# A change to a kernel

A Trainium2 kernel in raw Bass. Each change is traced through the code before it is run; then its result is given, and at the end why.

## The inputs

From the reference program:

~~~python
kernel_name = 'mk_seq_preln_d1_jaxref_r8_3b5cac'
_drawn_inputs = setup_inputs
def setup_inputs(seed: int=0):
    np.random.seed(seed)
    _w = jnp.asarray
    def _L0_attn_setup():
        import jax, jax.numpy as jnp
        import numpy as np
        B, T, C, H = (2, 256, 128, 16)
        D = C // H
        def _alibi_slopes(n_heads):
            return 2.0 ** (-(8.0 / n_heads) * jnp.arange(1, n_heads + 1, dtype=jnp.float32))
        key = jax.random.key(seed)
        k1, k2, k3 = jax.random.split(key, 3)
        return {'x': jax.random.normal(k1, (B, T, C), dtype=jnp.float32), 'w_attn': jax.random.normal(k2, (C, 3 * C), dtype=jnp.float32) * 0.02, 'b_attn': jnp.zeros((3 * C,), dtype=jnp.float32), 'w_proj': jax.random.normal(k3, (C, C), dtype=jnp.float32) * 0.02, 'b_proj': jnp.zeros((C,), dtype=jnp.float32)}
    _L0_attn_in = _L0_attn_setup()
    def _L0_ffn_setup():
        import jax, jax.numpy as jnp
        import numpy as np
        TEMPERATURE = 0.5
        CAPACITY_FACTOR = 1.25
        TOP_K = 1
        key = jax.random.key(seed)
        ks = jax.random.split(key, 5)
        B, S, D, H, E = (4, 256, 128, 256, 8)
        s = 0.02
        return {'x': jax.random.normal(ks[0], (B, S, D), jnp.float32), 'gate_w': jax.random.normal(ks[1], (E, D), jnp.float32) * s, 'gate_b': jnp.zeros((E,), jnp.float32), 'rms_w': jnp.ones((E,), jnp.float32), 'w1': jax.random.normal(ks[2], (E, D, H), jnp.float32) * s, 'b1': jnp.zeros((E, H), jnp.float32), 'w2': jax.random.normal(ks[3], (E, H, D), jnp.float32) * s, 'b2': jnp.zeros((E, D), jnp.float32)}
    _L0_ffn_in = _L0_ffn_setup()
    _d = {'L0_attn_x': _L0_attn_in['x'], 'L0_attn_w_attn': _L0_attn_in['w_attn'], 'L0_attn_b_attn': _L0_attn_in['b_attn'], 'L0_attn_w_proj': _L0_attn_in['w_proj'], 'L0_attn_b_proj': _L0_attn_in['b_proj'], 'L0_ffn_gate_w': _L0_ffn_in['gate_w'], 'L0_ffn_gate_b': _L0_ffn_in['gate_b'], 'L0_ffn_rms_w': _L0_ffn_in['rms_w'], 'L0_ffn_w1': _L0_ffn_in['w1'], 'L0_ffn_b1': _L0_ffn_in['b1'], 'L0_ffn_w2': _L0_ffn_in['w2'], 'L0_ffn_b2': _L0_ffn_in['b2']}
    _x0 = _d['L0_attn_x']
    _d['L0_attn_x'] = jax.random.normal(jax.random.fold_in(jax.random.key(seed), 1), (4, 512, 128), dtype=_x0.dtype)
    del _x0
    return _d
def setup_inputs(seed=0):
    import zlib
    import numpy as np
    out = dict(_drawn_inputs(seed))
    spreads = {'L0_attn_b_attn': (0.0, 0.392),
     'L0_attn_b_proj': (0.0, 0.1),
     'L0_ffn_gate_b': (0.0, 0.8),
     'L0_ffn_rms_w': (1.0, 0.6),
     'L0_ffn_b1': (0.0, 0.1),
     'L0_ffn_b2': (0.0, 0.1)}
    factors = {'L0_attn_w_attn': 4.022, 'L0_ffn_gate_w': 8.0}
    for name, (base, spread) in spreads.items():
        noise = np.random.default_rng([zlib.crc32(name.encode()), seed]).standard_normal(out[name].shape)
        drawn = base * np.exp(spread * noise) if base else spread * noise
        out[name] = jnp.asarray(drawn.astype(out[name].dtype))
    for name, factor in factors.items():
        out[name] = (out[name] * factor).astype(out[name].dtype)
    return out
~~~

## The kernel

This version passes the check below. Parts that the changes do not touch are left out, as marked.

~~~python
from contextlib import ExitStack
import concourse.bass as bass
from concourse import mybir
ALU = mybir.AluOpType
ACT = mybir.ActivationFunctionType
AX = mybir.AxisListType
F32 = mybir.dt.float32
F32R = mybir.dt.float32r
BF16 = mybir.dt.bfloat16
I32 = mybir.dt.int32
P = 128
QUADS = 4
QR = P // QUADS
TERMS = 3
MASKED = -3.0e38
MASKED_SCORE = -1.0e30
EPS_LN = 1e-5
EPS_F32 = 1.1920929e-07
EPS_GATE = 1e-6
RSQRT_GUESS = 0x5F3759DF
KINDS = 3
C_IDENT, C_MASK, C_KEY, C_QUERY = 0, 128, 640, 1152
def block_kernel(nc, x, w_attn, w_proj, w1, w2, columns, rows, consts, out):
    B, T, C = x.shape
    H = 16
    D = C // H
    NT = w2.shape[1]
    E = (columns.shape[1] - NT - 2) // 2
    TB = T // P
    SETS = H // QUADS
    KMAX = TERMS * D + 2
    KEXP = KMAX + 2
    UNITS = KINDS * QUADS
    CHUNKS = [(1, 0, 5), (2, 5, 10), (3, 10, 16)]
    HB = 8
    STACK_LOADS = 16 * 2 * TERMS * QUADS
    assert C == P and T == 512 and D == 8 and NT == 16
    MAX_BLOCKS = [[3], [2, 0], [1]]
    KEY_BLOCKS = [[0], [1, 3], [2]]
    KIND_AT = [0, 512, 1024]
    PCOLS = 1280
    with ExitStack() as ctx:
        def sb(name, shape, dt=F32):
            return ctx.enter_context(nc.sbuf_tensor(name, shape, dt))
        def bank(name):
            return ctx.enter_context(nc.psum_tensor(name, [P, 512], F32))
        def sem(name):
            return ctx.enter_context(nc.semaphore(name))
        cst = sb("cst", [P, C_QUERY + SETS])
        ident = cst[:, C_IDENT:C_IDENT + P]
        zeros = sb("zeros", [P, T])
# ... lines 52 to 54 left out
        w_attn_hi = sb("w_attn_hi", [P, 3 * C], F32R)
        w_attn_lo = sb("w_attn_lo", [P, 3 * C], F32R)
        w_proj_sb = sb("w_proj_sb", [P, C])
        w1_sb = sb("w1_sb", [P, NT * P])
        w1_hi = sb("w1_hi", [P, NT * P], F32R)
        w1_lo = sb("w1_lo", [P, NT * P], F32R)
        w2_sb = sb("w2_sb", [P, NT, C])
# ... lines 62 to 82 left out
        q_full = sb("q_full", [P, T])
        k_full = sb("k_full", [P, T])
        q_hi = sb("q_hi", [P, T], F32R)
        q_lo = sb("q_lo", [P, T], F32R)
        k_hi = sb("k_hi", [P, T], F32R)
        k_lo = sb("k_lo", [P, T], F32R)
        q_stack = [sb(f"q_stack{i}", [P, SETS, T], F32R) for i in range(2)]
        k_stack = [sb(f"k_stack{i}", [P, SETS, T], F32R) for i in range(2)]
        v_ones = [sb(f"v_ones{i}", [P, TB, SETS, QUADS, QR]) for i in range(2)]
        row_max = sb("row_max", [P, 2, TB * QUADS])
        unused = sb("unused", [P, 2, T])
        m_hi = sb("m_hi", [TB * QUADS, P], F32R)
        m_lo = sb("m_lo", [TB * QUADS, P], F32R)
        probs = sb("probs", [P, 2, QUADS, PCOLS])
# ... lines 97 to 99 left out
        yT = sb("yT", [P, T])
        x_res = sb("x_res", [P, TB, C])
        xb_res = sb("xb_res", [P, TB, C])
        x2 = sb("x2", [P, TB, C])
        stats2 = sb("stats2", [P, TB, 6])
        mv2 = sb("mv2", [P, TB, 2])
        rstd2 = sb("rstd2", [P, TB])
# ... lines 107 to 109 left out
        lg = sb("lg", [P, TB, E])
        lg2 = sb("lg2", [P, TB, E])
        lge = sb("lge", [P, TB, E])
        rt = sb("rt", [P, 6, TB])
        hidden = sb("hidden", [P, HB, T])
        ffn_T = sb("ffn_T", [P, T])
        result = sb("result", [P, TB, C])
        v_ring = [bank("v_ring0"), bank("v_ring1")]
        e_ring = [bank("e_ring0"), bank("e_ring1")]
# ... lines 119 to 126 left out
        w1_loaded = sem("w1_loaded")
        w2_loaded = sem("w2_loaded")
        xres_loaded = sem("xres_loaded")
        stack_loaded = sem("stack_loaded")
        m_loaded = sem("m_loaded")
        stored = sem("stored")
        wa_split = sem("wa_split")
        w1_split = sem("w1_split")
        v_const = sem("v_const")
        zeros_set = sem("zeros_set")
        mask_ready = sem("mask_ready")
        stack_const = sem("stack_const")
        v_filled = sem("v_filled")
        v_freed = sem("v_freed")
        e_filled = sem("e_filled")
# ... lines 142 to 144 left out
        dve_step = sem("dve_step")
        xn_ready = sem("xn_ready")
        xT_ready = sem("xT_ready")
        qk_ready = sem("qk_ready")
        qk_split = sem("qk_split")
        pool_step = sem("pool_step")
        v_ready = sem("v_ready")
        proj_in_read = sem("proj_in_read")
        set_scored = sem("set_scored")
# ... lines 154 to 160 left out
        z_ready = sem("z_ready")
# ... lines 162 to 168 left out
        result_ready = sem("result_ready")
        x_view = x.rearrange("b (n p) c -> b p n c", p=P)
        out_view = out.rearrange("b (n p) c -> b p n c", p=P)
        def next_set(b, s):
            return (b, s + 1) if s < SETS - 1 else (b + 1, 0)
        def chunk(b, s):
            for step, lo, hi in CHUNKS:
                if b >= 1 and s == step:
                    return range(lo, hi)
            return range(0)
        block = ctx.enter_context(nc.Block())
        @block.sync
        def _(sp):
            def load_x(b):
                if b >= 1:
                    sp.wait_ge(xn_ready, b)
                sp.dma_start(x_in[:], x_view[b]).then_inc(x_loaded, 16)
            def load_residual(b):
                if b >= 1:
                    sp.wait_ge(xb_ready, b)
                sp.dma_start(x_res[:], x_view[b]).then_inc(xres_loaded, 16)
            def load_stacks(b):
                if b < 2:
                    sp.wait_ge(stack_const, 2 * SETS * (b + 1))
                else:
                    sp.wait_ge(set_scored, SETS * (b - 1))
                for parts, dst, terms in ((q_hi, q_lo), q_stack[b % 2], (0, 0, 1)), ((k_hi, k_lo), k_stack[b % 2], (0, 1, 0)):
                    for part in (0, 1):
                        sp.wait_ge(qk_split, 4 * b + (1 + part if parts[0] is q_hi else 3 + part))
                        for g in range(TERMS):
                            if terms[g] != part:
                                continue
                            for q in range(QUADS):
                                sp.dma_start(dst[QR * q + g * D:QR * q + (g + 1) * D, :, :].bitcast(F32),
                                             parts[part][QR * q:QR * (q + 1), :].bitcast(F32)).then_inc(stack_loaded, 16)
            def load_max(b, s):
                sp.wait_ge(m_ready, SETS * b + s + 1)
                for r, part in ((KMAX, m_hi), (KMAX + 1, m_lo)):
                    sp.dma_start(q_stack[b % 2][r::QR, s, :].bitcast(F32), part[:].bitcast(F32)).then_inc(m_loaded, 16)
            def store(b):
                sp.wait_ge(result_ready, b + 1)
                sp.dma_start(out_view[b], result[:]).then_inc(stored, 16)
# ... lines 211 to 213 left out
            sp.dma_start(cols_sb[:], columns).then_inc(rows_loaded, 16)
            sp.dma_start(rows_sb[:], rows.to_broadcast([P, rows.shape[1]])).then_inc(rows_loaded, 16)
            sp.dma_start(w1_sb[:], w1).then_inc(w1_loaded, 16)
            load_stacks(0)
            sp.dma_start(w_proj_sb[:], w_proj).then_inc(wp_loaded, 16)
            sp.dma_start(w2_sb[:], w2).then_inc(w2_loaded, 16)
            load_residual(0)
            load_x(1)
            for b in range(B):
                for s in range(SETS):
                    load_max(b, s)
                    if s == 0 and b >= 1:
                        load_residual(b)
                        if b >= 2:
                            store(b - 2)
                        if b + 1 < B:
                            load_x(b + 1)
                    if s == 2 and b + 1 < B:
                        load_stacks(b + 1)
            store(B - 2)
            store(B - 1)
            sp.wait_ge(stored, 16 * B)
        @block.gpsimd
        def _(pool):
            def split(src, hi, lo, done, step):
                pool.tensor_copy(hi, src).then_inc(done, 1)
                pool.wait_ge(done, step + 1)
                pool.tensor_tensor(lo, src, hi.bitcast(F32), ALU.subtract).then_inc(done, 1)
            def split_qk(b):
                for n, (full, hi, lo) in enumerate(((q_full, q_hi, q_lo), (k_full, k_hi, k_lo))):
                    pool.wait_ge(qk_ready, 2 * b + n + 1)
                    if b >= 1 and n == 0:
                        pool.wait_ge(stack_loaded, STACK_LOADS * b)
                    split(full[:], hi[:], lo[:], qk_split, 4 * b + 2 * n)
            pool.memset(zeros[:], 0.0).then_inc(zeros_set, 1)
            pool.wait_ge(zeros_set, 1)
            pool.affine_select(out=ident_bf[:], in_=zeros[:, 0:P], compare_op=ALU.not_equal, fill=1.0, base=0,
                               pattern=[[1, P]], channel_multiplier=-1).then_inc(mask_ready, 1)
            pool.affine_select(out=score_mask[:], in_=zeros[:, 0:P], compare_op=ALU.is_ge, fill=MASKED_SCORE, base=0,
                               pattern=[[1, P]], channel_multiplier=-1).then_inc(mask_ready, 1)
            pool.wait_ge(wa_loaded, 16)
            split(w_attn_sb[:], w_attn_hi[:], w_attn_lo[:], wa_split, 0)
            pool.memset(v_ones[0][:], 0.0).then_inc(pool_step, 1)
            pool.wait_ge(pool_step, 1)
            for e in range(2):
                pool.memset(v_ones[0][:].rearrange("p n (s e) q i -> p (n s) e q i", e=2)[:, :, e, :, 16 + 8 * e:24 + 8 * e],
# ... lines 260 to 284 left out
        def _(act):
# ... lines 286 to 299 left out
            def gelu_tile(b, m):
                n = NT * b + m
                act.wait_ge(g_filled, n + 1)
                if b == 0 and m == 0:
                    act.wait_ge(rows_loaded, 32)
                if n >= HB:
                    act.wait_ge(ffn2_done, n - HB + 1)
                act.activation(hidden[:, n % HB, :], g_ring[n % 2][:], ACT.Gelu,
                               bias=b1_cols[:, m:m + 1]).then_inc(g_freed, 1)
            def evacuate_ffn(b):
                act.wait_ge(ffn2_done, NT * (b + 1))
                if b >= 1:
                    act.wait_ge(result_ready, b)
                act.activation(ffn_T[:], ffn_bank[:], ACT.Identity, bias=b2_sum[:, 0:1]).then_inc(ffn_evacuated, 1)
            def gate_exponentials(b):
                act.wait_ge(gate_in, b + 1)
                act.activation(lge[:], lg2[:], ACT.Exp, scale=2.0).then_inc(gate_exp, 1)
            act.wait_ge(zeros_set, 1)
            act.wait_ge(cst_loaded, 16)
            for i in range(2):
                for s in range(SETS):
                    act.activation(q_stack[i][:, s, :], zeros[:], ACT.Identity,
                                   bias=cst[:, C_QUERY + s:C_QUERY + s + 1]).then_inc(stack_const, 1)
                    act.activation(k_stack[i][:, s, :], cst[:, C_KEY:C_KEY + T], ACT.Copy).then_inc(stack_const, 1)
            for b in range(B):
                for s in range(SETS):
                    if s == 0 and b >= 2:
                        evacuate_ffn(b - 2)
                    for m in chunk(b, s):
                        gelu_tile(b - 1, m)
                    for kind in range(KINDS):
                        for q in range(QUADS):
                            exp_unit(b, s, kind, q)
                    if s == 0 and b >= 1:
                        gate_exponentials(b - 1)
                    if s % 2 == 1:
                        evacuate_pv(b, s // 2)
            evacuate_ffn(B - 2)
            gate_exponentials(B - 1)
            for m in range(NT):
                gelu_tile(B - 1, m)
            evacuate_ffn(B - 1)
        @block.tensor
        def _(pe):
            uses = [0]
            def v_bank():
                n = uses[0]
                uses[0] += 1
                if n >= 2:
                    pe.wait_ge(v_freed, n - 1)
                return v_ring[n % 2]
# ... lines 351 to 358 left out
            def transpose_x(b):
                pe.wait_ge(xn_ready, b + 1)
                if b == 0:
                    pe.wait_ge(cst_loaded, 16)
                dst = v_bank()
                for n in range(TB):
                    last = pe.transpose(dst[:, n * P:(n + 1) * P], xn[:, n, :], ident)
                last.then_inc(v_filled, 1)
            def project_qk(b, part):
                if part == 0:
                    pe.wait_ge(xT_ready, b + 1)
                    if b == 0:
                        pe.wait_ge(wa_split, 2)
                cols = slice(part * C, (part + 1) * C)
                dst = v_bank()
                split_product(dst[:], (w_attn_hi[:, cols], w_attn_lo[:, cols]), (xT_hi[:], xT_lo[:])).then_inc(v_filled, 1)
            def project_v(b):
                cols = slice(2 * C, 3 * C)
                dst = v_bank()
                for n in range(TB):
                    tok = slice(n * P, (n + 1) * P)
                    last = split_product(dst[:, tok], (xT_hi[:, tok], xT_lo[:, tok]), (w_attn_hi[:, cols], w_attn_lo[:, cols]))
                last.then_inc(v_filled, 1)
            def max_pair(b, s, k):
                if b == B:
                    return
                if k == 0:
                    pe.wait_ge(stack_loaded, STACK_LOADS * (b + 1))
                for q in (2 * (k // KINDS), 2 * (k // KINDS) + 1):
                    rows = slice(QR * q, QR * q + KMAX)
                    dst = v_bank()
                    at = 0
                    for n in MAX_BLOCKS[k % KINDS]:
                        last = pe.matmul(dst[:, at:at + P * (n + 1)], q_stack[b % 2][rows, s, n * P:(n + 1) * P],
                                         k_stack[b % 2][rows, s, 0:P * (n + 1)], start=True, stop=True,
                                         tile_position=(QR * q, 0))
                        at += P * (n + 1)
                    last.then_inc(v_filled, 1)
            def transpose_max(b, s):
                n = SETS * b + s
                pe.wait_ge(max_ready, n + 1)
                dst = v_bank()
                pe.transpose(dst[0:TB * QUADS, 0:P], row_max[:, n % 2, :], ident).then_inc(v_filled, 1)
            def exp_pair(b, s, k):
# ... lines 403 to 408 left out
                for q in (2 * (k % 2), 2 * (k % 2) + 1):
                    unit = UNITS * n + QUADS * kind + q
                    if unit >= 2:
                        pe.wait_ge(e_freed, unit - 1)
                    rows = slice(QR * q, QR * q + KEXP)
                    at = 0
                    for j in KEY_BLOCKS[kind]:
                        pe.matmul(e_ring[unit % 2][:, at:at + P * (TB - j)], k_stack[b % 2][rows, s, j * P:(j + 1) * P],
                                  q_stack[b % 2][rows, s, j * P:T], start=(at == 0), stop=False,
                                  tile_position=(QR * q, 0), skip_group_check=True)
                        at += P * (TB - j)
                for q in (2 * (k % 2), 2 * (k % 2) + 1):
                    unit = UNITS * n + QUADS * kind + q
                    blocks = len(KEY_BLOCKS[kind])
                    dst = e_ring[unit % 2][:].rearrange("p (a t) -> p a t", t=P)[:, 0::3, :][:, 0:blocks, :]
                    pe.matmul(dst, ident_bf[:], score_mask[:].unsqueeze(1).to_broadcast([P, blocks, P]),
# ... lines 425 to 450 left out
            def transpose_y(b, half):
                pe.wait_ge(pv_evacuated, 2 * b + half + 1)
                dst = v_bank()
                for n in range(TB):
                    last = pe.transpose(dst[:, n * P:(n + 1) * P], y_raw[:, half, n * P:(n + 1) * P], ident)
                last.then_inc(v_filled, 1)
# ... lines 457 to 471 left out
            def transpose_z(b):
                pe.wait_ge(z_ready, b + 1)
                dst = v_bank()
                for n in range(TB):
                    last = pe.transpose(dst[:, n * P:(n + 1) * P], z[:, n, :], ident)
                last.then_inc(v_filled, 1)
# ... lines 478 to 503 left out
            def transpose_ffn(b):
                pe.wait_ge(ffn_evacuated, b + 1)
                dst = v_bank()
                for n in range(TB):
                    last = pe.transpose(dst[:, n * P:(n + 1) * P], ffn_T[:, n * P:(n + 1) * P], ident)
                last.then_inc(v_filled, 1)
            def side(b, s, k):
                if s == 0 and b >= 1:
                    if k == 0 and b >= 2:
                        transpose_ffn(b - 2)
                    if k == 0:
                        transpose_y(b - 1, 0)
                        transpose_y(b - 1, 1)
# ... lines 517 to 521 left out
                        transpose_z(b - 1)
                    if k == 6:
                        logits(b - 1)
                if s == 1 and b + 1 < B:
                    if k == 2:
                        transpose_x(b + 1)
                    if k == 4:
                        project_qk(b + 1, 0)
                    if k == 5:
                        project_qk(b + 1, 1)
                    if k == 7:
                        project_v(b + 1)
                tiles = chunk(b, s)
                if k <= 1:
                    for m in tiles[3 * k:3 * k + 3]:
                        ffn1(b - 1, m)
                elif 3 <= k:
                    for m in tiles[k - 3:k - 2]:
                        ffn2(b - 1, m)
            transpose_x(0)
            project_qk(0, 0)
            project_qk(0, 1)
            project_v(0)
            for k in range(2 * KINDS):
                max_pair(0, 0, k)
            for b in range(B):
                for s in range(SETS):
                    transpose_max(b, s)
                    for k in range(9):
                        side(b, s, k)
                        if k < 2 * KINDS:
# ... lines 553 to 556 left out
                            pv(b, s, 0)
                        if k == 7:
                            pv(b, s, 1)
                    pv(b, s, 2)
            transpose_ffn(B - 2)
            transpose_y(B - 1, 0)
            transpose_y(B - 1, 1)
            transpose_y_norm(B - 1)
            project_y(B - 1)
            transpose_z(B - 1)
            logits(B - 1)
            for m in range(NT + 2):
                if m < NT:
                    ffn1(B - 1, m)
                if m >= 2:
                    ffn2(B - 1, m - 2)
            transpose_ffn(B - 1)
        @block.vector
        def _(dve):
            uses = [0]
            steps = [0]
            def v_bank():
                uses[0] += 1
                dve.wait_ge(v_filled, uses[0])
                return v_ring[(uses[0] - 1) % 2]
            def settle(ins):
                steps[0] += 1
                ins.then_inc(dve_step, 1)
                dve.wait_ge(dve_step, steps[0])
            def split(src, hi, lo, freed, ready):
                settle(dve.tensor_copy(hi, src))
                settle(dve.tensor_tensor(lo, src, hi.bitcast(F32), ALU.subtract))
                dve.sem_inc(freed, 1)
                dve.sem_inc(ready, 1)
# ... lines 591 to 610 left out
            def normalise_x(b):
                dve.wait_ge(x_loaded, 16 * (b + 1))
                if b >= 1:
                    dve.wait_ge(xT_ready, b)
                layernorm(x_in, stats1, mv1, rstd1, xn, xn_ready)
            def take_xT(b):
                bank_ = v_bank()
                split(bank_[:], xT_hi[:], xT_lo[:], v_freed, xT_ready)
            def take_q(b):
                bank_ = v_bank()
                if b == 0:
                    dve.wait_ge(rows_loaded, 32)
                else:
                    dve.wait_ge(qk_split, 4 * b)
                settle(dve.tensor_scalar(q_full[:], bank_[:], bq, float(D) ** -0.5, ALU.add, ALU.mult))
                dve.sem_inc(v_freed, 1)
                dve.sem_inc(qk_ready, 1)
            def take_k(b):
                bank_ = v_bank()
                settle(dve.tensor_scalar(k_full[:], bank_[:], bk, None, ALU.add))
                dve.sem_inc(v_freed, 1)
                dve.sem_inc(qk_ready, 1)
            def take_v(b):
                bank_ = v_bank()
                if b < 2:
# ... lines 636 to 690 left out
            def take_attention(b):
                bank_ = v_bank()
                dve.wait_ge(xb_ready, b + 1)
                settle(dve.tensor_tensor(x2[:], bank_[:].rearrange("p (n c) -> p n c", n=TB), xb_res[:], ALU.add))
                dve.sem_inc(v_freed, 1)
                dve.sem_inc(x2_ready, 1)
                layernorm(x2, stats2, mv2, rstd2, z, z_ready)
            def take_zT(b):
                bank_ = v_bank()
                if b >= 1:
                    dve.wait_ge(g_filled, NT * b)
                split(bank_[:], zT_hi[:], zT_lo[:], v_freed, zT_ready)
# ... lines 703 to 717 left out
            def take_gates(b):
                dve.wait_ge(gate_exp, b + 1)
                settle(dve.tensor_reduce(rt[:, 0, :], lge[:], AX.X, ALU.add))
                settle(dve.reciprocal(rt[:, 1, :], rt[:, 0, :]))
                settle(dve.tensor_scalar(rt[:, 2, :], rt[:, 1, :], EPS_GATE, None, ALU.add))
                settle(dve.reciprocal(rt[:, 3, :], rt[:, 2, :]))
                settle(dve.tensor_tensor(rt[:, 5, :], rt[:, 1, :], rt[:, 3, :], ALU.mult))
            def take_ffn(b):
                bank_ = v_bank()
                if b >= 1:
                    dve.wait_ge(stored, 16 * b)
                for n in range(TB):
                    ins = dve.scalar_tensor_tensor(out=result[:, n, :], in0=bank_[:, n * P:(n + 1) * P],
                                                   scalar=rt[:, 5, n:n + 1], in1=x2[:, n, :],
                                                   op0=ALU.mult, op1=ALU.add)
                settle(ins)
                dve.sem_inc(v_freed, 1)
                dve.sem_inc(result_ready, 1)
            def side(b, s, k):
                if s == 0 and b >= 1:
                    if k == 0 and b >= 2:
                        take_ffn(b - 2)
                    if k == 0:
                        take_y(b - 1, 0)
                        take_y(b - 1, 1)
# ... lines 743 to 747 left out
                        take_zT(b - 1)
                    if k == 6:
                        take_logits(b - 1)
                if s == 1 and b >= 1 and k == 0:
                    take_gates(b - 1)
                if s == 1 and b + 1 < B:
                    if k == 0:
                        normalise_x(b + 1)
                    if k == 2:
                        take_xT(b + 1)
                    if k == 4:
# ... lines 759 to 762 left out
                        take_v(b + 1)
                if b == 0 and s == 2 and k == 0:
                    settle(dve.tensor_reduce(b2_sum[:], b2_cols, AX.X, ALU.add))
            normalise_x(0)
            take_xT(0)
            take_q(0)
            take_k(0)
            take_v(0)
            dve.wait_ge(cst_loaded, 16)
            for k in range(2 * KINDS):
                max_pair(0, 0, k)
            for b in range(B):
                for s in range(SETS):
                    take_max(b, s)
                    for k in range(9):
                        side(b, s, k)
                        if k < 2 * KINDS:
                            max_pair(*next_set(b, s), k)
            take_ffn(B - 2)
            take_y(B - 1, 0)
            take_y(B - 1, 1)
            take_yT(B - 1)
            take_attention(B - 1)
            take_zT(B - 1)
            take_logits(B - 1)
            take_gates(B - 1)
            take_ffn(B - 1)
def constants(H, T):
    import numpy as np
    SETS = H // QUADS
    D = P // H
# ... lines 794 to 805 left out
    return c
def qk_order(a):
    import numpy as np
    parts = a.reshape(a.shape[:-1] + (3, QUADS, -1, 8))
    qk = parts[..., 0:2, :, :, :].swapaxes(-1, -2)
    return np.ascontiguousarray(np.concatenate(
        [qk.reshape(a.shape[:-1] + (-1,)), parts[..., 2, :, :, :].reshape(a.shape[:-1] + (-1,))], -1))
def kernel(**inputs):
    import numpy as np
    import concourse.bacc as bacc
# ... lines 816 to 818 left out
    E, C, F = w1.shape
# ... lines 820 to 834 left out
    args = [nc.dram_tensor(name, v.shape, mybir.dt.from_np(v.dtype), kind="ExternalInput").ap()
            for name, v in arrays.items()]
    args.append(nc.dram_tensor("out", x.shape, F32, kind="ExternalOutput").ap())
# ... lines 838 to 841 left out
~~~

## The check

Each version is built for the chip and then run in the instruction-level simulator with its race detector on. The run must end, and the outputs must be finite and agree with the reference within bounds. A version can fail by a data race, a semaphore race, a deadlock, NaN or inf, wrong values, a read of memory that it has not written, or a refusal by the build. The simulator fills memory that was never written with NaN and refuses most reads of bytes that still belong to an earlier tile.

## Change 1, to the kernel above

~~~diff
--- before.py
+++ after.py
@@ -31,9 +31,9 @@
     KMAX = TERMS * D + 2
     KEXP = KMAX + 2
     UNITS = KINDS * QUADS
-    CHUNKS = [(1, 0, 5), (2, 5, 10), (3, 10, 16)]
+    CHUNK = NT // SETS
     HB = 8
-    STACK_LOADS = 16 * 2 * TERMS * QUADS
+    HALF_LOADS = 16 * TERMS * QUADS
     assert C == P and T == 512 and D == 8 and NT == 16
     MAX_BLOCKS = [[3], [2, 0], [1]]
     KEY_BLOCKS = [[0], [1, 3], [2]]
@@ -55,7 +55,6 @@
         w_attn_hi = sb("w_attn_hi", [P, 3 * C], F32R)
         w_attn_lo = sb("w_attn_lo", [P, 3 * C], F32R)
         w_proj_sb = sb("w_proj_sb", [P, C])
-        w1_sb = sb("w1_sb", [P, NT * P])
         w1_hi = sb("w1_hi", [P, NT * P], F32R)
         w1_lo = sb("w1_lo", [P, NT * P], F32R)
         w2_sb = sb("w2_sb", [P, NT, C])
@@ -87,10 +86,10 @@
         k_hi = sb("k_hi", [P, T], F32R)
         k_lo = sb("k_lo", [P, T], F32R)
         q_stack = [sb(f"q_stack{i}", [P, SETS, T], F32R) for i in range(2)]
-        k_stack = [sb(f"k_stack{i}", [P, SETS, T], F32R) for i in range(2)]
+        k_stack = sb("k_stack", [P, SETS, QUADS, T], F32R)
         v_ones = [sb(f"v_ones{i}", [P, TB, SETS, QUADS, QR]) for i in range(2)]
         row_max = sb("row_max", [P, 2, TB * QUADS])
-        unused = sb("unused", [P, 2, T])
+        unused = sb("unused", [P, 2, T], BF16)
         m_hi = sb("m_hi", [TB * QUADS, P], F32R)
         m_lo = sb("m_lo", [TB * QUADS, P], F32R)
         probs = sb("probs", [P, 2, QUADS, PCOLS])
@@ -100,7 +99,7 @@
         yT = sb("yT", [P, T])
         x_res = sb("x_res", [P, TB, C])
         xb_res = sb("xb_res", [P, TB, C])
-        x2 = sb("x2", [P, TB, C])
+        x2 = [sb(f"x2_{i}", [P, TB, C]) for i in range(2)]
         stats2 = sb("stats2", [P, TB, 6])
         mv2 = sb("mv2", [P, TB, 2])
         rstd2 = sb("rstd2", [P, TB])
@@ -110,8 +109,10 @@
         lg = sb("lg", [P, TB, E])
         lg2 = sb("lg2", [P, TB, E])
         lge = sb("lge", [P, TB, E])
-        rt = sb("rt", [P, 6, TB])
+        rt = sb("rt", [P, 4, TB])
+        gate = [sb(f"gate{i}", [P, TB]) for i in range(2)]
         hidden = sb("hidden", [P, HB, T])
+        w1_sb = hidden[:, 0:NT * P // T, :].rearrange("p n t -> p (n t)")
         ffn_T = sb("ffn_T", [P, T])
         result = sb("result", [P, TB, C])
         v_ring = [bank("v_ring0"), bank("v_ring1")]
@@ -127,7 +128,8 @@
         w1_loaded = sem("w1_loaded")
         w2_loaded = sem("w2_loaded")
         xres_loaded = sem("xres_loaded")
-        stack_loaded = sem("stack_loaded")
+        q_loaded = sem("q_loaded")
+        k_loaded = [sem("k_loaded_low"), sem("k_loaded_high")]
         m_loaded = sem("m_loaded")
         stored = sem("stored")
         wa_split = sem("wa_split")
@@ -135,7 +137,9 @@
         v_const = sem("v_const")
         zeros_set = sem("zeros_set")
         mask_ready = sem("mask_ready")
-        stack_const = sem("stack_const")
+        q_const = sem("q_const")
+        k_zeros_of = [sem("k_zeros_low"), sem("k_zeros_high")]
+        k_const = sem("k_const")
         v_filled = sem("v_filled")
         v_freed = sem("v_freed")
         e_filled = sem("e_filled")
@@ -145,8 +149,10 @@
         dve_step = sem("dve_step")
         xn_ready = sem("xn_ready")
         xT_ready = sem("xT_ready")
-        qk_ready = sem("qk_ready")
-        qk_split = sem("qk_split")
+        q_ready = sem("q_ready")
+        k_ready = sem("k_ready")
+        q_split = sem("q_split")
+        k_split = sem("k_split")
         pool_step = sem("pool_step")
         v_ready = sem("v_ready")
         proj_in_read = sem("proj_in_read")
@@ -169,13 +175,15 @@
         result_ready = sem("result_ready")
         x_view = x.rearrange("b (n p) c -> b p n c", p=P)
         out_view = out.rearrange("b (n p) c -> b p n c", p=P)
+        def q_count(b):
+            return HALF_LOADS * b + 32 * max(0, b - 2)
         def next_set(b, s):
             return (b, s + 1) if s < SETS - 1 else (b + 1, 0)
         def chunk(b, s):
-            for step, lo, hi in CHUNKS:
-                if b >= 1 and s == step:
-                    return range(lo, hi)
-            return range(0)
+            n = SETS * b + s - SETS - 1
+            if n < 0:
+                return 0, range(0)
+            return n // SETS, range(n % SETS * CHUNK, (n % SETS + 1) * CHUNK)
         block = ctx.enter_context(nc.Block())
         @block.sync
         def _(sp):
@@ -187,20 +195,30 @@
                 if b >= 1:
                     sp.wait_ge(xb_ready, b)
                 sp.dma_start(x_res[:], x_view[b]).then_inc(xres_loaded, 16)
-            def load_stacks(b):
+            def load_q(b):
                 if b < 2:
-                    sp.wait_ge(stack_const, 2 * SETS * (b + 1))
+                    sp.wait_ge(q_const, SETS * (b + 1))
                 else:
                     sp.wait_ge(set_scored, SETS * (b - 1))
-                for parts, dst, terms in ((q_hi, q_lo), q_stack[b % 2], (0, 0, 1)), ((k_hi, k_lo), k_stack[b % 2], (0, 1, 0)):
-                    for part in (0, 1):
-                        sp.wait_ge(qk_split, 4 * b + (1 + part if parts[0] is q_hi else 3 + part))
-                        for g in range(TERMS):
-                            if terms[g] != part:
-                                continue
-                            for q in range(QUADS):
-                                sp.dma_start(dst[QR * q + g * D:QR * q + (g + 1) * D, :, :].bitcast(F32),
-                                             parts[part][QR * q:QR * (q + 1), :].bitcast(F32)).then_inc(stack_loaded, 16)
+                    for r in (KMAX, KMAX + 1):
+                        sp.dma_start(q_stack[b % 2][r::QR, :, :].bitcast(F32), zeros[0:SETS * QUADS, :]).then_inc(q_loaded, 16)
+                for g, part in ((0, 0), (1, 0), (2, 1)):
+                    sp.wait_ge(q_split, 2 * b + part + 1)
+                    for q in range(QUADS):
+                        sp.dma_start(q_stack[b % 2][QR * q + g * D:QR * q + (g + 1) * D, :, :].bitcast(F32),
+                                     (q_hi, q_lo)[part][QR * q:QR * (q + 1), :].bitcast(F32)).then_inc(q_loaded, 16)
+            def load_k(b, half):
+                if b == 0:
+                    sp.wait_ge(k_const, QUADS * (half + 1))
+                else:
+                    sp.wait_ge(set_scored, SETS * (b - 1) + 2 * half + 2)
+                slots = slice(2 * half, 2 * half + 2)
+                for g, part in ((0, 0), (2, 0), (1, 1)):
+                    sp.wait_ge(k_split, 2 * b + part + 1)
+                    for q in range(QUADS):
+                        rows = QR * q + half * QR // 2
+                        sp.dma_start(k_stack[QR * q + g * D:QR * q + (g + 1) * D, slots, q, :].bitcast(F32),
+                                     (k_hi, k_lo)[part][rows:rows + QR // 2, :].bitcast(F32)).then_inc(k_loaded[half], 16)
             def load_max(b, s):
                 sp.wait_ge(m_ready, SETS * b + s + 1)
                 for r, part in ((KMAX, m_hi), (KMAX + 1, m_lo)):
@@ -214,22 +232,28 @@
             sp.dma_start(cols_sb[:], columns).then_inc(rows_loaded, 16)
             sp.dma_start(rows_sb[:], rows.to_broadcast([P, rows.shape[1]])).then_inc(rows_loaded, 16)
             sp.dma_start(w1_sb[:], w1).then_inc(w1_loaded, 16)
-            load_stacks(0)
+            load_q(0)
+            load_k(0, 0)
+            load_k(0, 1)
             sp.dma_start(w_proj_sb[:], w_proj).then_inc(wp_loaded, 16)
             sp.dma_start(w2_sb[:], w2).then_inc(w2_loaded, 16)
             load_residual(0)
             load_x(1)
+            load_max(0, 0)
             for b in range(B):
                 for s in range(SETS):
-                    load_max(b, s)
                     if s == 0 and b >= 1:
+                        load_k(b, 1)
                         load_residual(b)
-                        if b >= 2:
-                            store(b - 2)
                         if b + 1 < B:
                             load_x(b + 1)
+                    if s == 1 and b >= 2:
+                        store(b - 2)
                     if s == 2 and b + 1 < B:
-                        load_stacks(b + 1)
+                        load_q(b + 1)
+                        load_k(b + 1, 0)
+                    if next_set(b, s)[0] < B:
+                        load_max(*next_set(b, s))
             store(B - 2)
             store(B - 1)
             sp.wait_ge(stored, 16 * B)
@@ -240,11 +264,14 @@
                 pool.wait_ge(done, step + 1)
                 pool.tensor_tensor(lo, src, hi.bitcast(F32), ALU.subtract).then_inc(done, 1)
             def split_qk(b):
-                for n, (full, hi, lo) in enumerate(((q_full, q_hi, q_lo), (k_full, k_hi, k_lo))):
-                    pool.wait_ge(qk_ready, 2 * b + n + 1)
-                    if b >= 1 and n == 0:
-                        pool.wait_ge(stack_loaded, STACK_LOADS * b)
-                    split(full[:], hi[:], lo[:], qk_split, 4 * b + 2 * n)
+                for full, hi, lo, parts, loads, count in (
+                        (q_full, q_hi, q_lo, q_split, [q_loaded], q_count(b)),
+                        (k_full, k_hi, k_lo, k_split, k_loaded, HALF_LOADS * b)):
+                    pool.wait_ge(parts, 2 * b + 1)
+                    if b >= 1:
+                        for loaded in loads:
+                            pool.wait_ge(loaded, count)
+                    pool.tensor_tensor(lo[:], full[:], hi[:].bitcast(F32), ALU.subtract).then_inc(parts, 1)
             pool.memset(zeros[:], 0.0).then_inc(zeros_set, 1)
             pool.wait_ge(zeros_set, 1)
             pool.affine_select(out=ident_bf[:], in_=zeros[:, 0:P], compare_op=ALU.not_equal, fill=1.0, base=0,
@@ -253,6 +280,7 @@
                                pattern=[[1, P]], channel_multiplier=-1).then_inc(mask_ready, 1)
             pool.wait_ge(wa_loaded, 16)
             split(w_attn_sb[:], w_attn_hi[:], w_attn_lo[:], wa_split, 0)
+            pool.memset(k_stack[:, 2:4, :, :].bitcast(F32), 0.0).then_inc(k_zeros_of[1], 1)
             pool.memset(v_ones[0][:], 0.0).then_inc(pool_step, 1)
             pool.wait_ge(pool_step, 1)
             for e in range(2):
@@ -302,6 +330,7 @@
                 act.wait_ge(g_filled, n + 1)
                 if b == 0 and m == 0:
                     act.wait_ge(rows_loaded, 32)
+                    act.wait_ge(w1_split, 2)
                 if n >= HB:
                     act.wait_ge(ffn2_done, n - HB + 1)
                 act.activation(hidden[:, n % HB, :], g_ring[n % 2][:], ACT.Gelu,
@@ -314,30 +343,56 @@
             def gate_exponentials(b):
                 act.wait_ge(gate_in, b + 1)
                 act.activation(lge[:], lg2[:], ACT.Exp, scale=2.0).then_inc(gate_exp, 1)
+            def split_high(b):
+                for full, hi, ready, parts, loads, count in (
+                        (q_full, q_hi, q_ready, q_split, [q_loaded], q_count(b)),
+                        (k_full, k_hi, k_ready, k_split, k_loaded, HALF_LOADS * b)):
+                    act.wait_ge(ready, b + 1)
+                    if b >= 1:
+                        for loaded in loads:
+                            act.wait_ge(loaded, count)
+                    act.activation(hi[:], full[:], ACT.Copy).then_inc(parts, 1)
+            def q_constants(i):
+                for s in range(SETS):
+                    act.activation(q_stack[i][:, s, :], zeros[:], ACT.Identity,
+                                   bias=cst[:, C_QUERY + s:C_QUERY + s + 1]).then_inc(q_const, 1)
+            def k_constants(half):
+                act.wait_ge(k_zeros_of[half], 1)
+                for q in range(QUADS):
+                    rows = slice(QR * q, QR * (q + 1))
+                    act.activation(k_stack[rows, 2 * half:2 * half + 2, q, :],
+                                   cst[rows, C_KEY:C_KEY + T].unsqueeze(1).to_broadcast([QR, 2, T]),
+                                   ACT.Copy).then_inc(k_const, 1)
             act.wait_ge(zeros_set, 1)
             act.wait_ge(cst_loaded, 16)
-            for i in range(2):
-                for s in range(SETS):
-                    act.activation(q_stack[i][:, s, :], zeros[:], ACT.Identity,
-                                   bias=cst[:, C_QUERY + s:C_QUERY + s + 1]).then_inc(stack_const, 1)
-                    act.activation(k_stack[i][:, s, :], cst[:, C_KEY:C_KEY + T], ACT.Copy).then_inc(stack_const, 1)
+            q_constants(0)
+            k_constants(0)
+            split_high(0)
+            k_constants(1)
+            q_constants(1)
             for b in range(B):
                 for s in range(SETS):
-                    if s == 0 and b >= 2:
+                    if s == 1 and b >= 2:
                         evacuate_ffn(b - 2)
-                    for m in chunk(b, s):
-                        gelu_tile(b - 1, m)
+                    fb, tiles = chunk(b, s)
+                    for m in tiles:
+                        gelu_tile(fb, m)
                     for kind in range(KINDS):
                         for q in range(QUADS):
                             exp_unit(b, s, kind, q)
                     if s == 0 and b >= 1:
                         gate_exponentials(b - 1)
+                    if s == 1 and b + 1 < B:
+                        split_high(b + 1)
                     if s % 2 == 1:
                         evacuate_pv(b, s // 2)
+            for m in chunk(B, 0)[1]:
+                gelu_tile(B - 2, m)
             evacuate_ffn(B - 2)
-            gate_exponentials(B - 1)
             for m in range(NT):
                 gelu_tile(B - 1, m)
+                if m == CHUNK:
+                    gate_exponentials(B - 1)
             evacuate_ffn(B - 1)
         @block.tensor
         def _(pe):
@@ -383,15 +438,14 @@
                 if b == B:
                     return
                 if k == 0:
-                    pe.wait_ge(stack_loaded, STACK_LOADS * (b + 1))
+                    pe.wait_ge(q_loaded, q_count(b + 1))
+                    pe.wait_ge(k_loaded[s // 2], HALF_LOADS * (b + 1))
                 for q in (2 * (k // KINDS), 2 * (k // KINDS) + 1):
-                    rows = slice(QR * q, QR * q + KMAX)
                     dst = v_bank()
                     at = 0
                     for n in MAX_BLOCKS[k % KINDS]:
-                        last = pe.matmul(dst[:, at:at + P * (n + 1)], q_stack[b % 2][rows, s, n * P:(n + 1) * P],
-                                         k_stack[b % 2][rows, s, 0:P * (n + 1)], start=True, stop=True,
-                                         tile_position=(QR * q, 0))
+                        last = pe.matmul(dst[:, at:at + P * (n + 1)], q_stack[b % 2][:, s, n * P:(n + 1) * P],
+                                         k_stack[:, s, q, 0:P * (n + 1)], start=True, stop=True)
                         at += P * (n + 1)
                     last.then_inc(v_filled, 1)
             def transpose_max(b, s):
@@ -410,15 +464,12 @@
                     unit = UNITS * n + QUADS * kind + q
                     if unit >= 2:
                         pe.wait_ge(e_freed, unit - 1)
-                    rows = slice(QR * q, QR * q + KEXP)
                     at = 0
                     for j in KEY_BLOCKS[kind]:
-                        pe.matmul(e_ring[unit % 2][:, at:at + P * (TB - j)], k_stack[b % 2][rows, s, j * P:(j + 1) * P],
-                                  q_stack[b % 2][rows, s, j * P:T], start=(at == 0), stop=False,
-                                  tile_position=(QR * q, 0), skip_group_check=True)
+                        pe.matmul(e_ring[unit % 2][:, at:at + P * (TB - j)], k_stack[:, s, q, j * P:(j + 1) * P],
+                                  q_stack[b % 2][:, s, j * P:T], start=(at == 0), stop=False,
+                                  skip_group_check=True)
                         at += P * (TB - j)
-                for q in (2 * (k % 2), 2 * (k % 2) + 1):
-                    unit = UNITS * n + QUADS * kind + q
                     blocks = len(KEY_BLOCKS[kind])
                     dst = e_ring[unit % 2][:].rearrange("p (a t) -> p a t", t=P)[:, 0::3, :][:, 0:blocks, :]
                     pe.matmul(dst, ident_bf[:], score_mask[:].unsqueeze(1).to_broadcast([P, blocks, P]),
@@ -509,8 +560,6 @@
                 last.then_inc(v_filled, 1)
             def side(b, s, k):
                 if s == 0 and b >= 1:
-                    if k == 0 and b >= 2:
-                        transpose_ffn(b - 2)
                     if k == 0:
                         transpose_y(b - 1, 0)
                         transpose_y(b - 1, 1)
@@ -522,6 +571,8 @@
                         transpose_z(b - 1)
                     if k == 6:
                         logits(b - 1)
+                if s == 1 and b >= 2 and k == 1:
+                    transpose_ffn(b - 2)
                 if s == 1 and b + 1 < B:
                     if k == 2:
                         transpose_x(b + 1)
@@ -531,22 +582,22 @@
                         project_qk(b + 1, 1)
                     if k == 7:
                         project_v(b + 1)
-                tiles = chunk(b, s)
+                fb, tiles = chunk(b, s)
                 if k <= 1:
-                    for m in tiles[3 * k:3 * k + 3]:
-                        ffn1(b - 1, m)
+                    for m in tiles[2 * k:2 * k + 2]:
+                        ffn1(fb, m)
                 elif 3 <= k:
                     for m in tiles[k - 3:k - 2]:
-                        ffn2(b - 1, m)
+                        ffn2(fb, m)
             transpose_x(0)
             project_qk(0, 0)
             project_qk(0, 1)
             project_v(0)
             for k in range(2 * KINDS):
                 max_pair(0, 0, k)
+            transpose_max(0, 0)
             for b in range(B):
                 for s in range(SETS):
-                    transpose_max(b, s)
                     for k in range(9):
                         side(b, s, k)
                         if k < 2 * KINDS:
@@ -557,19 +608,29 @@
                             pv(b, s, 0)
                         if k == 7:
                             pv(b, s, 1)
+                        if k == 7 and next_set(b, s)[0] < B:
+                            transpose_max(*next_set(b, s))
                     pv(b, s, 2)
-            transpose_ffn(B - 2)
+            _, tiles = chunk(B, 0)
             transpose_y(B - 1, 0)
             transpose_y(B - 1, 1)
+            ffn1(B - 2, tiles[0])
+            ffn1(B - 2, tiles[1])
             transpose_y_norm(B - 1)
+            ffn1(B - 2, tiles[2])
+            ffn1(B - 2, tiles[3])
             project_y(B - 1)
+            for m in tiles:
+                ffn2(B - 2, m)
+            transpose_ffn(B - 2)
             transpose_z(B - 1)
-            logits(B - 1)
             for m in range(NT + 2):
                 if m < NT:
                     ffn1(B - 1, m)
                 if m >= 2:
                     ffn2(B - 1, m - 2)
+                if m == 2:
+                    logits(B - 1)
             transpose_ffn(B - 1)
         @block.vector
         def _(dve):
@@ -621,15 +682,17 @@
                 if b == 0:
                     dve.wait_ge(rows_loaded, 32)
                 else:
-                    dve.wait_ge(qk_split, 4 * b)
+                    dve.wait_ge(q_split, 2 * b)
                 settle(dve.tensor_scalar(q_full[:], bank_[:], bq, float(D) ** -0.5, ALU.add, ALU.mult))
                 dve.sem_inc(v_freed, 1)
-                dve.sem_inc(qk_ready, 1)
+                dve.sem_inc(q_ready, 1)
             def take_k(b):
                 bank_ = v_bank()
+                if b >= 1:
+                    dve.wait_ge(k_split, 2 * b)
                 settle(dve.tensor_scalar(k_full[:], bank_[:], bk, None, ALU.add))
                 dve.sem_inc(v_freed, 1)
-                dve.sem_inc(qk_ready, 1)
+                dve.sem_inc(k_ready, 1)
             def take_v(b):
                 bank_ = v_bank()
                 if b < 2:
@@ -691,10 +754,10 @@
             def take_attention(b):
                 bank_ = v_bank()
                 dve.wait_ge(xb_ready, b + 1)
-                settle(dve.tensor_tensor(x2[:], bank_[:].rearrange("p (n c) -> p n c", n=TB), xb_res[:], ALU.add))
+                settle(dve.tensor_tensor(x2[b % 2][:], bank_[:].rearrange("p (n c) -> p n c", n=TB), xb_res[:], ALU.add))
                 dve.sem_inc(v_freed, 1)
                 dve.sem_inc(x2_ready, 1)
-                layernorm(x2, stats2, mv2, rstd2, z, z_ready)
+                layernorm(x2[b % 2], stats2, mv2, rstd2, z, z_ready)
             def take_zT(b):
                 bank_ = v_bank()
                 if b >= 1:
@@ -721,22 +784,20 @@
                 settle(dve.reciprocal(rt[:, 1, :], rt[:, 0, :]))
                 settle(dve.tensor_scalar(rt[:, 2, :], rt[:, 1, :], EPS_GATE, None, ALU.add))
                 settle(dve.reciprocal(rt[:, 3, :], rt[:, 2, :]))
-                settle(dve.tensor_tensor(rt[:, 5, :], rt[:, 1, :], rt[:, 3, :], ALU.mult))
+                settle(dve.tensor_tensor(gate[b % 2][:], rt[:, 1, :], rt[:, 3, :], ALU.mult))
             def take_ffn(b):
                 bank_ = v_bank()
                 if b >= 1:
                     dve.wait_ge(stored, 16 * b)
                 for n in range(TB):
                     ins = dve.scalar_tensor_tensor(out=result[:, n, :], in0=bank_[:, n * P:(n + 1) * P],
-                                                   scalar=rt[:, 5, n:n + 1], in1=x2[:, n, :],
+                                                   scalar=gate[b % 2][:, n:n + 1], in1=x2[b % 2][:, n, :],
                                                    op0=ALU.mult, op1=ALU.add)
                 settle(ins)
                 dve.sem_inc(v_freed, 1)
                 dve.sem_inc(result_ready, 1)
             def side(b, s, k):
                 if s == 0 and b >= 1:
-                    if k == 0 and b >= 2:
-                        take_ffn(b - 2)
                     if k == 0:
                         take_y(b - 1, 0)
                         take_y(b - 1, 1)
@@ -748,11 +809,14 @@
                         take_zT(b - 1)
                     if k == 6:
                         take_logits(b - 1)
-                if s == 1 and b >= 1 and k == 0:
-                    take_gates(b - 1)
+                if s == 1 and k == 0:
+                    if b >= 1:
+                        take_gates(b - 1)
+                    if b + 1 < B:
+                        normalise_x(b + 1)
+                if s == 1 and b >= 2 and k == 1:
+                    take_ffn(b - 2)
                 if s == 1 and b + 1 < B:
-                    if k == 0:
-                        normalise_x(b + 1)
                     if k == 2:
                         take_xT(b + 1)
                     if k == 4:
@@ -763,6 +827,7 @@
                         take_v(b + 1)
                 if b == 0 and s == 2 and k == 0:
                     settle(dve.tensor_reduce(b2_sum[:], b2_cols, AX.X, ALU.add))
+            dve.memset(k_stack[:, 0:2, :, :].bitcast(F32), 0.0).then_inc(k_zeros_of[0], 1)
             normalise_x(0)
             take_xT(0)
             take_q(0)
@@ -771,18 +836,20 @@
             dve.wait_ge(cst_loaded, 16)
             for k in range(2 * KINDS):
                 max_pair(0, 0, k)
+            take_max(0, 0)
             for b in range(B):
                 for s in range(SETS):
-                    take_max(b, s)
                     for k in range(9):
                         side(b, s, k)
                         if k < 2 * KINDS:
                             max_pair(*next_set(b, s), k)
-            take_ffn(B - 2)
+                        if k == 7 and next_set(b, s)[0] < B:
+                            take_max(*next_set(b, s))
             take_y(B - 1, 0)
             take_y(B - 1, 1)
             take_yT(B - 1)
             take_attention(B - 1)
+            take_ffn(B - 2)
             take_zT(B - 1)
             take_logits(B - 1)
             take_gates(B - 1)
@@ -806,10 +873,10 @@
     return c
 def qk_order(a):
     import numpy as np
-    parts = a.reshape(a.shape[:-1] + (3, QUADS, -1, 8))
-    qk = parts[..., 0:2, :, :, :].swapaxes(-1, -2)
-    return np.ascontiguousarray(np.concatenate(
-        [qk.reshape(a.shape[:-1] + (-1,)), parts[..., 2, :, :, :].reshape(a.shape[:-1] + (-1,))], -1))
+    q, k, v = np.split(a.reshape(-1, 3 * P), 3, 1)
+    q = q.reshape(-1, QUADS, 4, 8).swapaxes(-1, -2)
+    k = k.reshape(-1, QUADS, 2, 2, 8).swapaxes(-1, -2)
+    return np.concatenate([q.reshape(-1, P), k.reshape(-1, P), v], 1).reshape(a.shape)
 def kernel(**inputs):
     import numpy as np
     import concourse.bacc as bacc
~~~

### Trace

1. Hunks in order.
- Constants: `CHUNKS` becomes `CHUNK = NT // SETS` = 4; `STACK_LOADS` becomes `HALF_LOADS` = 16·3·4 = 192.
- Buffers: `w1_sb` becomes a view of `hidden[:, 0:4, :]`; `k_stack` becomes one `[P, 4, 4, 512]` F32R tensor; `unused` is BF16; `x2` and `gate` are doubled; `rt` goes from 6 to 4 rows.
- Semaphores: q/k versions of ready, split, loaded and const, plus `k_zeros_of`.
- `q_count`, `chunk`: new counts and schedule.
- SP: `load_q`, `load_k(b, half)`, an earlier `load_max`, a later `store`.
- Pool: only the low part of the split, plus a memset of `k_stack[:, 2:4]`.
- ACT: `split_high`, `q_constants`, `k_constants`, a `w1_split` wait, `evacuate_ffn` at s == 1.
- PE: 128-row score matmuls without `tile_position`; moved `transpose_max`, `transpose_ffn`, tail.
- DVE: the mirrored order, a memset of `k_stack[:, 0:2]`, new x2/gate indices.
- Host: `qk_order`.

2. Space. `k_stack` grows from 2·8192 = 16384 to 4·4·512·4 = 32768 bytes. `w1_sb` gives back 8192, `unused` 2048; the second `x2` costs 2048, and `gate` (32) equals what `rt` gives back. Net +8192 bytes per partition. The printed tensors add up to about 187.5 KB of about 208 KiB; several allocation lines are left out, so the total cannot be formed. This stays an open risk.

3. Does the new contraction give the same scores? `k_stack[:, s, q, :]` is zero outside rows 32q to 32q+31: DVE and Pool memset halves 0 and 1, then `k_constants(half)` writes only `rows = slice(QR * q, QR * (q + 1))` at slot q. `load_k` writes rows 32q+8g to 32q+8g+7 of slot q. Other quads therefore contribute zero times finite q.
The max matmul now includes rows KMAX = 26 and 27, which `load_max` fills with maxima. For b ≥ 2 `load_q` writes zeros into them first. For b < 2 they hold `cst[:, C_QUERY + s]`; that body and rows 28 to 31 sit in the left-out `constants`. A nonzero query value in rows 26 and 27 would only matter if it changed the maximum; rows 28 to 31 cannot be checked.

4. Data layout. q rows are (quad, d, set), and the destination `[8, SETS, T]` walks d then set. k is `reshape(-1, QUADS, 2, 2, 8).swapaxes(-1, -2)`, hence (quad, half, d, slot); `rows = QR * q + half * QR // 2` takes 16 rows into `[8, 2, 512]`. Head 4·quad + 2·half + slot matches set 2·half + slot in both. Terms: q is hi, hi, lo; k is hi at g = 0 and 2, lo at g = 1, as before. Zeros `[16, 512]` fill `[4, 4, 512]`, 8192 elements each.

5. Load counts. `load_q` makes 12 transfers = 192, plus 32 from b = 2. After b = 0, 1, 2, 3 the totals are 192, 384, 608, 832; `q_count(b + 1)` gives the same four values. Each `k_loaded[half]` gains 192 per block, and `max_pair` waits `HALF_LOADS * (b + 1)`. All waits are for full totals.

6. Can `load_k` overwrite keys in use? Half 0 for b = 1 is requested at (0,2) and waits `set_scored` ≥ 0 + 0 + 2, so sets 0 and 1 of block 0 are scored. Half 1 waits `SETS * (b - 1) + 4`, all four sets. The max matmuls of those sets precede their score matmuls on PE, whose matmuls the Trainium skill's TensorE page says complete in program order. `load_q(2)` waits `set_scored` ≥ 4 before touching `q_stack[0]`. The left-out part of `exp_pair` must increment `set_scored`; its site is unchanged.

7. Startup values. `k_const` reaches 4 after half 0 and 8 after half 1; `load_k(0, 0)` and `load_k(0, 1)` wait exactly these. `q_const` reaches 4 and 8 for `load_q(0)` and `load_q(1)`. ACT runs `k_constants(0)` after the DVE memset, which is DVE's first instruction, then `split_high(0)`, then `k_constants(1)`, whose zeros Pool makes early. DVE's `take_q(0)` does not wait for ACT constants, so no cycle forms.

8. Two engines increment `q_split`: is a wait ambiguous? ACT makes 2b+1; Pool waits `2 * b + 1` and makes 2b+2. ACT's next increment needs `q_ready` b+2, and `take_q(b + 1)` first waits `q_split` ≥ 2(b+1). `take_k` has the matching new wait. The increments are totally ordered. Both engines wait for the previous loads before rewriting hi and lo.

9. FFN schedule. `chunk(1, 1)` has n = 0, tiles 0 to 3 of block 0; `chunk(2, 0)` has n = 3, tiles 12 to 15. ffn1 takes 2 tiles at k = 0 and 2 at k = 1; ffn2 takes one at k = 3 to 6. ACT's evacuation at (2,1) therefore has `ffn2_done` 16. `transpose_ffn(0)` follows at k = 1, before ffn2 of block 1 starts at k = 3, so `ffn_bank` is drained first. Gelu 4c+3 waits for `ffn2_done` 4c−4, the prior chunks. `hidden` slot reuse stays covered.

10. The `w1_sb` alias: gelu first writes `hidden` at n = 0 after `act.wait_ge(w1_split, 2)`. The Pool call that splits w1 is left out; `split` increments twice, so 2 matches one split. `rt` rows used in print are 0 to 3; the left-out `take_logits` cannot be checked for row 4.

11. v-bank order at k = 7: PE does `project_v`, pv, `transpose_max`; DVE does `take_v`, `take_max`. At (b,1), k = 1: `transpose_ffn` against `take_ffn`, then max pairs. Tail on PE: y, y, y_norm, project_y, ffn(2), z, logits, ffn(3). DVE: y, y, yT, attention, ffn(2), zT, logits, gates, ffn(3). They agree.

12. `take_zT(b)` waits `g_filled` 16b; tiles 12 to 15 of block b−1 are issued at (b+1,0), k ≤ 1, before `transpose_z`. For b = 3 the tail issues them first. `x2[b % 2]` is rewritten at (b+2+1,0) for block b+2, after `take_ffn(b)` at (b+2,1); `gate` follows the same alternation.

13. SP blocking. At (2,1) `store(0)` waits for `result_ready` 1, made at DVE k = 1 of that set; PE's (2,1) scoring needs only the `load_max(2, 1)` issued at the end of (2,0). At (b,2) `load_q(b + 1)` needs `split_high(b + 1)`, run by ACT at (b,1) after its twelve exp units. Its input comes from DVE k = 4 and 5, which needs no later ACT work. At the tail `gate_exponentials(3)` follows gelu m = 4, and PE issues logits at m = 2. No cycle.

14. Operands. ACT writes start at partitions 0, 32, 64, 96; memsets go to SBUF; score matmuls write one bank of at most 512 columns. `unused` as BF16 is a discarded output in the left-out `max_pair`; a maximum rounded there would only shift the softmax, since the same m is subtracted before exp.

15. Weighing. No printed line yields a fault. The riskiest new access is `load_k` into the single `k_stack`, closed by the `set_scored` waits. Remaining doubts are SBUF space and left-out uses of `rt` and `cst` rows. The forecast is a pass.

Verdict before the run: it passes the check (chance of passing: 79 in 100).

### Result

The version passed the check.

## Why change 1 passed

A near version failed with a semaphore race:

~~~text
SemaphoreRace: PE (I-1091) waits for semaphore $109 k_loaded >= 192, which can be met by SP (I-76) (incremented it to 16), SP (I-77) (incremented it to 32), SP (I-78) (incremented it to 48), SP (I-79) (incremented it to 64), SP (I-81) (incremented it to 80), SP (I-82) (incremented it to 96), SP (I-83) (incremented it to 112), SP (I-84) (incremented it to 128), SP (I-86) (incremented it to 144), SP (I-87) (incremented it to 160), SP (I-88) (incremented it to 176), SP (I-89) (incremented it to 192) and also by SP (I-79) (incremented it to 64), SP (I-81) (incremented it to 80), SP (I-82) (incremented it to 96), SP (I-83) (incremented it to 112), SP (I-84) (incremented it to 128), SP (I-86) (inc [cut]
~~~

From that version to this one (the hunks that bear on the fault; 2 others are left out):

~~~diff
--- before.py
+++ after.py
@@ -130,5 +130,5 @@
         xres_loaded = sem("xres_loaded")
         q_loaded = sem("q_loaded")
-        k_loaded = sem("k_loaded")
+        k_loaded = [sem("k_loaded_low"), sem("k_loaded_high")]
         m_loaded = sem("m_loaded")
         stored = sem("stored")
@@ -219,5 +219,5 @@
                         rows = QR * q + half * QR // 2
                         sp.dma_start(k_stack[QR * q + g * D:QR * q + (g + 1) * D, slots, q, :].bitcast(F32),
-                                     (k_hi, k_lo)[part][rows:rows + QR // 2, :].bitcast(F32)).then_inc(k_loaded, 16)
+                                     (k_hi, k_lo)[part][rows:rows + QR // 2, :].bitcast(F32)).then_inc(k_loaded[half], 16)
             def load_max(b, s):
                 sp.wait_ge(m_ready, SETS * b + s + 1)
@@ -434,5 +440,5 @@
                 if k == 0:
                     pe.wait_ge(q_loaded, q_count(b + 1))
-                    pe.wait_ge(k_loaded, HALF_LOADS * (2 * b + s // 2 + 1))
+                    pe.wait_ge(k_loaded[s // 2], HALF_LOADS * (b + 1))
                 for q in (2 * (k // KINDS), 2 * (k // KINDS) + 1):
                     dst = v_bank()
~~~

The easiest place to break was the completion count behind the two halves of `k_stack`. SP issues `load_k(0, 0)` and `load_k(0, 1)` back to back. Between them stand waits on `k_const` and `k_split`, but none on the first half's completion, so both groups of 12 transfers can be in flight together.

The near version gave both groups one `k_loaded`. PE's first wait, for 192, could then be met by the 12 listed SP transfers or by another set. The second set leaves out I-76 to I-78, and the message is cut before what replaces them; by the printed order of the loads, only half-1 transfers can stand in there for unfinished half-0 ones. PE could then read slots 0 and 1 too early.

Here `.then_inc(k_loaded[half], 16)` and `pe.wait_ge(k_loaded[s // 2], HALF_LOADS * (b + 1))` make 192 = 12·16 the sum of one half's transfers only. Across blocks, `load_k` waits on `set_scored`. PE scores a set only after its max matmuls passed the `k_loaded` wait, so an older count is complete before the same semaphore grows again.

The deciding rule is in the message: a wait must not be satisfiable by different increments. The Trainium skill's DMA page gives the hardware reason: the completions of transfers are not ordered by their queue, and it advises one semaphore per in-flight slot.

The trace in hindsight. The forecast was right. Steps 5 and 6 carry it, but step 5 only counts totals: it never asks whether half 1's increments could fill half 0's wait, and step 15 credits `set_scored` alone. The risk the near version exposed was closed without being named.

Step 2 is false in "about 187.5 KB": the printed tensors sum to 188,160 bytes, with E = 8. Its net of +8192 bytes is right.

The pass settles, for the simulator, the doubts about space, the left-out `constants` rows, `rt` row 4 in `take_logits` and the rounded `unused`. Steps 3, 6 and 9 to 14 leaned on left-out lines; step 14's account of a rounded maximum was a guess.

To carry over. When one group of DMA loads is split into halves that are waited for separately, check whether both halves can be in flight on one semaphore; a total that equals one half's count proves nothing unless only that half can supply it.
